# A change to a kernel

A Trainium2 kernel in raw Bass for eight cores. Each change is traced through the code before it is run; then its result is given, and at the end why.

## The inputs

From the reference program:

~~~python
kernel_name = 'mk_seq_postln_d1_jaxref_1024_6e1247'
def setup_inputs(seed: int = 0):
    np.random.seed(seed)
    _w = jnp.asarray
    def _L0_attn_setup():
        import jax, jax.numpy as jnp
        import numpy as np
        B, L, D = (4, 2048, 1024)
        S = 4096
        DV = 1024
        key = jax.random.key(seed)
        k1, k2, k3 = jax.random.split(key, 3)
        return {'inputs': jax.random.normal(k1, (B, L, D), dtype=jnp.float32), 'key_param_tokens': jax.random.normal(k2, (S, D), dtype=jnp.float32), 'value_param_tokens': jax.random.normal(k3, (S, DV), dtype=jnp.float32)}
    _L0_attn_in = _L0_attn_setup()
    def _L0_ffn_setup():
        import jax, jax.numpy as jnp
        import numpy as np
        B, S, D_MODEL, D_HIDDEN = (4, 2048, 1024, 4096)
        def act_quant(x):
            scale = 127.0 / jnp.clip(jnp.max(jnp.abs(x), axis=-1, keepdims=True), 1e-05)
            return jnp.clip(jnp.round(x * scale), -128, 127) / scale
        def weight_quant(w):
            scale = 1.0 / jnp.clip(jnp.mean(jnp.abs(w)), 1e-05)
            return jnp.clip(jnp.round(w * scale), -1, 1) / scale
        def bit_linear(x, w):
            xq = x + jax.lax.stop_gradient(act_quant(x) - x)
            wq = w + jax.lax.stop_gradient(weight_quant(w) - w)
            return jnp.einsum('bsd,hd->bsh', xq, wq)
        def depthwise_conv1d(x_bcl, w, b):
            y = jax.lax.conv_general_dilated(x_bcl, w, window_strides=(1,), padding=[(1, 1)], dimension_numbers=('NCH', 'OIH', 'NCH'), feature_group_count=x_bcl.shape[1])
            return y + b[None, :, None]
        key = jax.random.key(seed)
        ks = jax.random.split(key, 5)
        lim1 = 1.0 / np.sqrt(D_MODEL)
        lim2 = 1.0 / np.sqrt(D_HIDDEN)
        limc = 1.0 / np.sqrt(3.0)
        return {'x': jax.random.normal(ks[0], (B, S, D_MODEL), dtype=jnp.float32), 'w1': jax.random.uniform(ks[1], (D_HIDDEN, D_MODEL), jnp.float32, -lim1, lim1), 'conv_w': jax.random.uniform(ks[2], (D_HIDDEN, 1, 3), jnp.float32, -limc, limc), 'conv_b': jax.random.uniform(ks[3], (D_HIDDEN,), jnp.float32, -limc, limc), 'w2': jax.random.uniform(ks[4], (D_MODEL, D_HIDDEN), jnp.float32, -lim2, lim2)}
    _L0_ffn_in = _L0_ffn_setup()
    _d = {
        "L0_attn_inputs": _L0_attn_in["inputs"],
        "L0_attn_key_param_tokens": _L0_attn_in["key_param_tokens"],
        "L0_attn_value_param_tokens": _L0_attn_in["value_param_tokens"],
        "L0_ffn_w1": _L0_ffn_in["w1"],
        "L0_ffn_conv_w": _L0_ffn_in["conv_w"],
        "L0_ffn_conv_b": _L0_ffn_in["conv_b"],
        "L0_ffn_w2": _L0_ffn_in["w2"],
    }
    _x0 = _d["L0_attn_inputs"]
    _d["L0_attn_inputs"] = jax.random.normal(jax.random.fold_in(jax.random.key(seed), 1), (16, 2048, 1024), dtype=_x0.dtype)
    del _x0
    return _d
~~~

## The kernel

This version passes the check below.

~~~python
import contextlib
import numpy as np
import concourse.bass as bass
import concourse.mybir as mybir
from concourse.ap import AP
from concourse.bass_utils import run_bass_kernel_spmd
F32 = mybir.dt.float32
BF16 = mybir.dt.bfloat16
I32 = mybir.dt.int32
I16 = mybir.dt.int16
I8 = mybir.dt.int8
F8 = mybir.dt.float8e4
AF = mybir.ActivationFunctionType
ALU = mybir.AluOpType
AX = mybir.AxisListType
ENGINES = ("sync", "gpsimd", "vector", "scalar", "tensor")
MAGIC = 12582912.0
def W(*items):
    out = []
    for it in items:
        if it is None:
            continue
        if isinstance(it, tuple) and it and all(
                sub is None or isinstance(sub, tuple) for sub in it):
            for sub in it:
                if sub is not None and sub[1] > 0:
                    out.append(sub)
            continue
        s, v = it
        if v > 0:
            out.append((s, v))
    return tuple(out)
TRUNCATE_AT = None
class Sched:
    def __init__(self):
        self.streams = {e: [] for e in ENGINES}
        self.cnt = {}
        self.seq = 0
        self.sections = {}
    def mark(self, name):
        self.sections[name] = (self.seq, dict(self.cnt))
    def n(self, sem):
        return self.cnt.get(sem, 0)
    def cur(self, sem):
        return (sem, self.cnt.get(sem, 0))
    def op(self, eng, emit, waits=(), inc=None, inc_n=1):
        if inc is not None:
            self.cnt[inc] = self.cnt.get(inc, 0) + inc_n
        co = {}
        for s, v in waits:
            if co.get(s, -1) < v:
                co[s] = v
        self.streams[eng].append(
            (tuple(co.items()), emit, (inc, inc_n) if inc else None, self.seq))
        self.seq += 1
        return (inc, self.cnt[inc]) if inc else None
    def barrier(self):
        f = W(*[(s, v) for s, v in self.cnt.items()])
        for e in ENGINES:
            self.streams[e].append((f, None, None, self.seq))
        self.seq += 1
    def emit(self, block, sems):
        cutoff, fence = None, None
        if TRUNCATE_AT is not None:
            cutoff, fcnt = self.sections[TRUNCATE_AT]
            fence = W(*[(s, v) for s, v in fcnt.items()])
        def run(eng_obj, stream):
            waited = {}
            for waits, emitf, inc, seq in stream:
                if cutoff is not None and seq >= cutoff:
                    continue
                for s, v in waits:
                    if waited.get(s, -1) < v:
                        eng_obj.wait_ge(sems[s], v)
                        waited[s] = v
                if emitf is not None:
                    instr = emitf(eng_obj)
                    if inc is not None:
                        instr.then_inc(sems[inc[0]], inc[1])
            if fence is not None:
                for s, v in fence:
                    if waited.get(s, -1) < v:
                        eng_obj.wait_ge(sems[s], v)
        for name in ENGINES:
            getattr(block, name)((lambda st: (lambda e: run(e, st)))(self.streams[name]))
def build_core(D=1024, S=4096, H=4096, L=2048, Bc=2):
    TA = 512
    T = Bc * L
    d8, s32, h32 = D // 128, S // 128, H // 128
    nA = T // TA
    nT = TA // 128
    nW = T // TA
    nWq = L // TA
    sqrtS = float(np.float32(np.sqrt(S)))
    ndh = max(1, D // 512)
    dw = D // ndh
    nbn = max(1, D // 512)
    UW = 512
    NWT = 4
    nKc, nVc = 16, 16
    kc_w = S // nKc
    vc_n = s32 // nVc
    assert L % TA == 0 and T % TA == 0 and ndh == 2 and d8 == 8 and h32 == 32
    assert (H * D) & (H * D - 1) == 0
    nc = bass.Bass("TRN2", target_bir_lowering=False)
    x_in = nc.dram_tensor("x", [T, D], F32, kind="ExternalInput").ap()
    xT_in = nc.dram_tensor("xT", [nA, 128, d8 * TA], F32, kind="ExternalInput").ap()
    kT_in = nc.dram_tensor("kT", [nKc, 128, d8 * kc_w], F32, kind="ExternalInput").ap()
    v_in = nc.dram_tensor("v", [128, s32 * D], F32, kind="ExternalInput").ap()
    w1T_in = nc.dram_tensor("w1T", [D, H], F32, kind="ExternalInput").ap()
    w2T_in = nc.dram_tensor("w2T", [H, D], F32, kind="ExternalInput").ap()
    cwb_in = nc.dram_tensor("cwb", [H, 4], F32, kind="ExternalInput").ap()
    out_hbm = nc.dram_tensor("out", [T, D], F32, kind="ExternalOutput").ap()
    y_sc = nc.dram_tensor("y_sc", [T, D], F32, kind="Internal").ap()
    yqT_sc = nc.dram_tensor("yqT_sc", [D, T], BF16, kind="Internal").ap()
    w1T_sc = nc.dram_tensor("w1T_sc", [D, H], F8, kind="Internal").ap()
    w2T_sc = nc.dram_tensor("w2T_sc", [H, D], F8, kind="Internal").ap()
    outer = contextlib.ExitStack()
    sbuf = lambda name, shape, dt=F32: outer.enter_context(nc.sbuf_tensor(name, shape, dt))
    sem_names = (["pe", "ve", "ac", "gp", "qc", "qxT", "qw1", "qw2", "qt", "qh"]
                 + [f"qk{i}" for i in range(nKc)] + [f"qv{i}" for i in range(nVc)]
                 + [f"qx{i}" for i in range(3)] + [f"qy{i}" for i in range(3)]
                 + [f"qq{i}" for i in range(2)] + [f"qg{i}" for i in range(NWT)]
                 + [f"qs{i}" for i in range(2)] + [f"ql{i}" for i in range(2)]
                 + [f"qo{i}" for i in range(2)])
    sems = {s: outer.enter_context(nc.semaphore(s)) for s in sem_names}
    sc = Sched()
    O = sc.op
    pA = outer.enter_context(nc.psum_tensor("pA", [128, 2048], F32))
    pB = outer.enter_context(nc.psum_tensor("pB", [128, 1536], F32))
    pC = pB[:, 1024:1536]
    pDf = outer.enter_context(nc.psum_tensor("pD", [128, 512], F32))
    pD = pDf.bitcast(BF16)
    identb = sbuf("identb", [128, 128], BF16)
    identf = sbuf("identf", [128, 128], F32)
    ones_c = sbuf("ones_c", [128, 1], F32)
    ones_sq = sbuf("ones_sq", [128, 128], F32)
    ry_all = sbuf("ry_all", [128, T // 128], F32)
    R1 = sbuf("R1", [128, 16384], F32)
    R2 = sbuf("R2", [128, 16384], F32)
    R3 = sbuf("R3", [128, 8192], F32)
    mhalf = sbuf("mhalf", [128, 4], F32)
    cwb_sb = sbuf("cwb_sb", [128, h32 * 4], F32)
    wtot = sbuf("wtot", [128, 2], F32)
    wsc = sbuf("wsc", [128, 2], F32)
    mwv = sbuf("mwv", [128, 2], F32)
    m2s_col = sbuf("m2s_col", [128, 1], F32)
    def ident_init(g, buf):
        return g.affine_select(out=buf[:], in_=buf[:], compare_op=ALU.not_equal,
                               fill=1.0, base=0, pattern=[[-1, 128]],
                               channel_multiplier=1)
    pa = contextlib.ExitStack()
    asb = lambda name, shape, dt=F32: pa.enter_context(nc.sbuf_tensor(name, shape, dt))
    KT = R1.bitcast(BF16)
    W8 = R1.bitcast(F8)
    W1T = W8[:, 0:d8 * H]
    W2T = W8[:, d8 * H:d8 * H + h32 * D]
    V_sb = R2.bitcast(BF16)
    g_sb = R3.bitcast(BF16)
    xT_sb = asb("xT_sb", [128, d8 * TA], BF16)
    z = [asb(f"z{i}", [128, D], F32) for i in range(3)]
    qtmp = asb("qtmp", [128, D // 2], F32)
    yqb = [asb(f"yqb{i}", [128, D], BF16) for i in range(2)]
    yqT_sb = asb("yqT_sb", [128, D], BF16)
    sq = [asb(f"sq{i}", [128, TA], F32) for i in range(2)]
    acc = asb("acc", [128, TA], F32)
    wtmp = [asb(f"wtmp{i}", [128, UW], F32) for i in range(NWT)]
    wqi = asb("wqi", [128, UW], I16)
    wqb = [asb(f"wqb{i}", [128, UW], F8) for i in range(2)]
    nU1 = (d8 * H) // UW
    nU2 = (h32 * D) // UW
    wsum = asb("wsum", [128, nU1 + nU2], F32)
    rl2 = asb("rl2", [128, nT], F32)
    rl2a = asb("rl2a", [128, nT], F32)
    bnst = asb("bnst", [128, nbn * 6], F32)
    mv = asb("mv", [128, 2], F32)
    ve1 = asb("ve1", [128, 1], F32)
    rstd = asb("rstd", [128, 1], F32)
    am = asb("am", [128, 2], F32)
    def load_xT(i):
        return O("gpsimd", lambda g, i=i: g.dma_start(
            out=xT_sb[:], in_=xT_in[i]),
            W(last["xT"]), "qxT", 16)
    last = {k: None for k in ("xT", "mm1", "pC", "pD", "acc", "rl2", "y", "yqT", "ry", "mm2")}
    pA_free = [None] * 4
    pB_free = [None] * 2
    sq_free = [None] * 2
    z_free = [None] * 3
    yqb_free = [None] * 2
    yqTs_free = [None]
    xT_ok = load_xT(0)
    k_ok, v_ok = [], []
    for c in range(nKc):
        k_ok.append(O("gpsimd", lambda g, c=c: g.dma_start(
            out=KT[:, d8 * kc_w * c:d8 * kc_w * (c + 1)], in_=kT_in[c]),
            (), f"qk{c}", 16))
    O("gpsimd", lambda g: g.memset(identb[:], 0.0), (), "gp")
    O("gpsimd", lambda g: ident_init(g, identb), W(sc.cur("gp")), "gp")
    O("gpsimd", lambda g: g.memset(identf[:], 0.0), (), "gp")
    O("gpsimd", lambda g: ident_init(g, identf), W(sc.cur("gp")), "gp")
    for buf, val in ((ones_c, 1.0), (ones_sq, 1.0), (mhalf, -0.5)):
        O("gpsimd", lambda g, b=buf, v=val: g.memset(b[:], v), (), "gp")
    consts_ok = sc.cur("gp")
    for c in range(nVc):
        v_ok.append(O("gpsimd", lambda g, c=c: g.dma_start(
            out=V_sb[:, D * vc_n * c:D * vc_n * (c + 1)],
            in_=v_in[:, D * vc_n * c:D * vc_n * (c + 1)]),
            (), f"qv{c}", 16))
    O("sync", lambda s: s.dma_start(
        out=cwb_sb[:].rearrange("p (c k) -> p c k", c=h32),
        in_=cwb_in.rearrange("(c p) k -> p c k", p=128)), (), "qc", 16)
    cwb_ok = sc.cur("qc")
    x_ld = {}
    def load_x(n):
        b = n % 3
        x_ld[n] = O("gpsimd", lambda s, n=n, b=b: s.dma_start(
            out=z[b][:], in_=x_in[128 * n:128 * (n + 1), :]),
            W(z_free[b]), f"qx{b}", 16)
    units = ([(w1T_in, w1T_sc, r, cc, 0) for r in range(d8) for cc in range(H // UW)]
             + [(w2T_in, w2T_sc, r, cc, 1) for r in range(h32) for cc in range(D // UW)])
    nU = len(units)
    wst = {"ld": 0, "n": 0, "free": [None] * NWT, "qfree": [None] * 2, "scale_ok": None}
    w_ld = {}
    def issue_wload():
        u = wst["ld"]
        if u >= 2 * nU:
            return
        wst["ld"] += 1
        src, _, r, cc, _ = units[u % nU]
        b = u % NWT
        w_ld[u] = O("sync", lambda s, src=src, r=r, cc=cc, b=b: s.dma_start(
            out=wtmp[b][:], in_=src[128 * r:128 * (r + 1), UW * cc:UW * (cc + 1)]),
            W(wst["free"][b]), f"qg{b}", 16)
    sums_ok = [None, None]
    def mean_unit(u, on_act):
        b = u % NWT
        if on_act:
            O("scalar", lambda s: s.activation(
                wtmp[b][:], wtmp[b][:], AF.Abs, accum_out=wsum[:, u:u + 1]),
                W(w_ld.pop(u)), "ac")
            wst["free"][b] = sums_ok[0] = sc.cur("ac")
        else:
            O("vector", lambda v: v.reduce_sum(
                wsum[:, u:u + 1], wtmp[b][:], axis=AX.X, apply_absolute_value=True),
                W(w_ld.pop(u)), "ve")
            wst["free"][b] = sums_ok[1] = sc.cur("ve")
        issue_wload()
    def mean_finalize():
        O("vector", lambda v: v.reduce_sum(wtot[:, 0:1], wsum[:, 0:nU1], axis=AX.X),
          W(*sums_ok), "ve")
        O("vector", lambda v: v.reduce_sum(wtot[:, 1:2], wsum[:, nU1:nU1 + nU2], axis=AX.X),
          W(*sums_ok), "ve")
        O("tensor", lambda t: t.matmul(pC[:, 8:10], ones_sq[:], wtot[:],
                                       start=True, stop=True),
          W(sc.cur("ve"), consts_ok, last["pC"]), "pe")
        O("vector", lambda v: v.tensor_scalar(wtot[:], pC[:, 8:10], 1.0 / (H * D), 1e-5,
                                              ALU.mult, ALU.max), W(sc.cur("pe")), "ve")
        last["pC"] = sc.cur("ve")
        O("vector", lambda v: v.reciprocal(wsc[:], wtot[:]), W(sc.cur("ve")), "ve")
        wst["scale_ok"] = sc.cur("ve")
        O("vector", lambda v: v.reciprocal(mwv[:], wsc[:]), W(sc.cur("ve")), "ve")
        O("vector", lambda v: v.tensor_scalar(m2s_col[:], mwv[:, 1:2], 1.0 / 127.0, None,
                                              ALU.mult), W(sc.cur("ve")), "ve")
        wst["mw_ok"] = sc.cur("ve")
        wst["wq_col_ok"] = sc.cur("ve")
    def tern_unit(u):
        b, qb = u % NWT, u % 2
        _, dst, r, cc, col = units[u - nU]
        O("vector", lambda v, b=b, col=col: v.tensor_scalar(
            wqi[:], wtmp[b][:], wsc[:, col:col + 1], None, ALU.mult),
            W(w_ld.pop(u), wst["scale_ok"], sc.cur("ve")), "ve")
        O("vector", lambda v, qb=qb: v.tensor_scalar(
            wqb[qb][:], wqi[:], 1.0, -1.0, ALU.min, ALU.max, saturate=False),
            W(sc.cur("ve"), wst["qfree"][qb]), "ve")
        wst["free"][b] = sc.cur("ve")
        wst["qfree"][qb] = O("sync", lambda s, dst=dst, r=r, cc=cc, qb=qb: s.dma_start(
            out=dst[128 * r:128 * (r + 1), UW * cc:UW * (cc + 1)], in_=wqb[qb][:]),
            W(sc.cur("ve")), f"qs{qb}", 16)
        issue_wload()
    means = list(range(nU))
    terns = list(range(nU, 2 * nU))
    def wstep(n, on_act=False):
        for _ in range(n):
            if means:
                mean_unit(means.pop(0), on_act)
                if not means:
                    mean_finalize()
            elif terns:
                tern_unit(terns.pop(0))
    def emit_yq(n, q_ok):
        b = n % 2
        for j in range(d8):
            O("tensor", lambda t, j=j, b=b: t.transpose(
                pD[:, 128 * j:128 * (j + 1)],
                yqb[b][:, 128 * j:128 * (j + 1)], identb[:]),
                W(q_ok, last["pD"], consts_ok) if j == 0 else (),
                "pe" if j == d8 - 1 else None)
        yqb_free[b] = sc.cur("pe")
        O("vector", lambda v, b=b: v.tensor_copy(yqT_sb[:], pD[:]),
          W(sc.cur("pe"), yqTs_free[0]), "ve")
        last["pD"] = sc.cur("ve")
        yqTs_free[0] = O("gpsimd", lambda s, n=n, b=b: s.dma_start(
            out=yqT_sc.rearrange("(j p) t -> p j t", p=128)[:, :, 128 * n:128 * (n + 1)],
            in_=yqT_sb[:].rearrange("p (j t) -> p j t", j=d8)),
            W(sc.cur("ve")), "qq0", 16)
        last["yqT"] = None
    for n in range(3):
        load_x(n)
    wst["free"] = [v_ok[-1]] * NWT
    for _ in range(NWT):
        issue_wload()
    def kcol(ss, j):
        return d8 * kc_w * (128 * ss // kc_w) + kc_w * j + (128 * ss) % kc_w
    pend_yq = []
    later = []
    def ln1(n, tt, zb, ps, banks, mm_ok, rl2_ok):
        t = {}
        def evac():
            O("vector", lambda v: v.scalar_tensor_tensor(
                z[zb][:], ps, rl2[:, tt:tt + 1], z[zb][:],
                ALU.mult, ALU.add), W(mm_ok, rl2_ok, x_ld.pop(n)), "ve")
            t["z"] = sc.cur("ve")
            for free, k in banks:
                free[k] = t["z"]
        def stats():
            for bb in range(nbn):
                O("vector", lambda v, bb=bb: v.bn_stats(
                    bnst[:, 6 * bb:6 * (bb + 1)], z[zb][:, 512 * bb:512 * (bb + 1)]),
                    W(t["z"]), "ve")
        def aggr():
            O("vector", lambda v: v.bn_aggr(mv[:], bnst[:]), W(sc.cur("ve")), "ve")
            O("vector", lambda v: v.tensor_scalar(ve1[:], mv[:, 1:2], 1e-5, None, ALU.add),
              W(sc.cur("ve")), "ve")
            t["mv"] = sc.cur("ve")
            t["rstd"] = O("gpsimd", lambda g: g.tensor_tensor(
                rstd[:], ve1[:], mhalf[:, 0:1], ALU.pow),
                W(sc.cur("ve"), consts_ok), "gp")
        def norm():
            O("vector", lambda v: v.tensor_scalar(
                z[zb][:], z[zb][:], mv[:, 0:1], rstd[:], ALU.subtract, ALU.mult),
                W(t["rstd"], t["z"], t["mv"]), "ve")
            t["y"] = sc.cur("ve")
            t["st"] = O("gpsimd", lambda s: s.dma_start(
                out=y_sc[128 * n:128 * (n + 1), :], in_=z[zb][:]),
                W(t["y"]), f"qy{zb}", 16)
        def maxabs():
            O("vector", lambda v: v.reduce_max(
                am[:, 0:1], z[zb][:], axis=AX.X, apply_absolute_value=True), W(t["y"]), "ve")
        def scales():
            O("vector", lambda v: v.tensor_scalar(am[:, 0:1], am[:, 0:1], 1e-5, None, ALU.max),
              W(sc.cur("ve")), "ve")
            am_ok = sc.cur("ve")
            O("vector", lambda v: v.reciprocal(am[:, 1:2], am[:, 0:1]), W(am_ok), "ve")
            O("vector", lambda v: v.tensor_scalar(
                ry_all[:, n:n + 1], am[:, 0:1], 1.0 / 127.0, None, ALU.mult),
                W(am_ok), "ve")
            O("vector", lambda v: v.tensor_scalar(am[:, 1:2], am[:, 1:2], 127.0, None, ALU.mult),
              W(sc.cur("ve")), "ve")
            t["am"] = sc.cur("ve")
        def quant1(hh):
            sl = slice(512 * hh, 512 * (hh + 1))
            O("vector", lambda v: v.tensor_scalar(
                qtmp[:], z[zb][:, sl], am[:, 1:2], MAGIC, ALU.mult, ALU.add),
                W(sc.cur("ve"), t["am"]), "ve")
            O("vector", lambda v: v.tensor_scalar(
                yqb[n % 2][:, sl], qtmp[:], MAGIC, None, ALU.subtract),
                W(sc.cur("ve"), yqb_free[n % 2]), "ve")
        def done():
            quant1(1)
            z_free[zb] = (t["st"], sc.cur("ve"))
            if n + 3 < nA * nT:
                load_x(n + 3)
            pend_yq.append((n, sc.cur("ve")))
        return [evac, stats, aggr, norm, maxabs, scales, lambda: quant1(0), done]
    def row_norms():
        for c in range(nT):
            O("tensor", lambda t, c=c: t.matmul(
                pC[:, c:c + 1], acc[:, 128 * c:128 * (c + 1)], ones_c[:],
                start=True, stop=True),
                W(acc_ok, last["pC"], consts_ok) if c == 0 else (),
                "pe" if c == nT - 1 else None)
        last["acc"] = sc.cur("pe")
        O("vector", lambda v: v.tensor_scalar(
            rl2a[:], pC[:, 0:nT], 1.0 / S, None, ALU.mult),
            W(sc.cur("pe"), last["rl2"]), "ve")
        last["pC"] = sc.cur("ve")
        last["rl2"] = O("gpsimd", lambda g: g.tensor_tensor(
            rl2[:], rl2a[:], mhalf[:, 0:nT], ALU.pow),
            W(sc.cur("ve"), consts_ok), "gp")
        return last["rl2"]
    def mm2(dst, tt, h, k, free):
        O("tensor", lambda t: t.matmul(
            dst, g_sb[:, k * TA + 128 * tt:k * TA + 128 * (tt + 1)],
            V_sb[:, k * D + dw * h:k * D + dw * (h + 1)],
            start=(k == 0), stop=(k == s32 - 1)),
            W(g_ok[k], v_ok[k // vc_n], free if k == 0 else None),
            "pe" if k == s32 - 1 else None)
    for i in range(nA):
        g_ok = []
        for ss in range(s32):
            b = ss % 2
            lo = 512 * b
            for j in range(d8):
                O("tensor", lambda t, ss=ss, j=j, lo=lo: t.matmul(
                    pB[:, lo:lo + TA],
                    KT[:, kcol(ss, j):kcol(ss, j) + 128],
                    xT_sb[:, j * TA:(j + 1) * TA],
                    start=(j == 0), stop=(j == d8 - 1)),
                    W(xT_ok, k_ok[(128 * ss) // kc_w], pB_free[b]) if j == 0 else (),
                    "pe" if j == d8 - 1 else None)
            mm_ok = sc.cur("pe")
            O("scalar", lambda s, ss=ss, lo=lo: s.activation(
                g_sb[:, ss * TA:(ss + 1) * TA], pB[:, lo:lo + TA], AF.Gelu),
                W(mm_ok, last["mm2"] if ss == 0 and i > 0 else None), "ac")
            pB_free[b] = sc.cur("ac")
            g_ok.append(sc.cur("ac"))
            O("scalar", lambda s, ss=ss, b=b: s.activation(
                sq[b][:], g_sb[:, ss * TA:(ss + 1) * TA], AF.Square),
                W(sc.cur("ac"), sq_free[b]), "ac")
            if ss == 0:
                O("vector", lambda v, b=b: v.tensor_copy(acc[:], sq[b][:]),
                  W(sc.cur("ac"), last["acc"]), "ve")
            else:
                O("vector", lambda v, b=b: v.tensor_tensor(acc[:], acc[:], sq[b][:], ALU.add),
                  W(sc.cur("ac"), acc_ok), "ve")
            acc_ok = sc.cur("ve")
            sq_free[b] = acc_ok
            if later:
                later.pop(0)()
            elif i > 0 and (means or ss % 2 or i == nA - 1):
                wstep(1)
            if ss % 8 == 5 and pend_yq:
                emit_yq(*pend_yq.pop(0))
        while later:
            later.pop(0)()
        last["xT"] = sc.cur("pe")
        if i + 1 < nA:
            xT_ok = load_xT(i + 1)
        if i == 0:
            places = [(pA[:, 0:512], pA[:, 512:1024]), (pA[:, 1024:1536], pA[:, 1536:2048]),
                      (pB[:, 0:512], pB[:, 512:1024])]
            pB_old = (pB_free[0], pB_free[1])
            m_ok = {}
            for k in range(s32):
                for tt in range(3):
                    for h in range(ndh):
                        mm2(places[tt][h], tt, h, k, pB_old if tt == 2 else None)
                    m_ok[tt] = sc.cur("pe")
                if k == 3:
                    rl2_ok = row_norms()
            parts = [ln1(tt, tt, tt, ps, banks, m_ok[tt], rl2_ok) for tt, ps, banks in (
                (0, pA[:, 0:D], ((pA_free, 0), (pA_free, 1))),
                (1, pA[:, 1024:1024 + D], ((pA_free, 2), (pA_free, 3))),
                (2, pB[:, 0:D], ((pB_free, 0), (pB_free, 1))))]
            for p in parts:
                p[0]()
            for step in parts[0][1:]:
                step()
            later += parts[1][1:] + parts[2][1:]
        for tt in range(3 if i == 0 else 0, nT):
            n = i * nT + tt
            zb = n % 3
            b0 = 0 if i == 0 else 2 * (tt % 2)
            for h in range(ndh):
                for k in range(s32):
                    mm2(pA[:, 512 * (b0 + h):512 * (b0 + h) + dw], tt, h, k, pA_free[b0 + h])
                mm_ok = sc.cur("pe")
                if h == 0 and len(pend_yq) == 2:
                    emit_yq(*pend_yq.pop(0))
                if tt == 0 and h == 0:
                    rl2_ok = row_norms()
            steps = ln1(n, tt, zb, pA[:, 512 * b0:512 * b0 + D],
                        ((pA_free, b0), (pA_free, b0 + 1)), mm_ok, rl2_ok)
            if tt == nT - 1 and i + 1 < nA:
                wstep(8, True)
                later += steps
                continue
            for q, step in enumerate(steps):
                step()
                if i > 0 and q in (2, 7):
                    wstep(3 if means else 1 + (q == 2), True)
        last["mm2"] = sc.cur("pe")
    wstep(len(terns))
    while pend_yq:
        emit_yq(*pend_yq.pop(0))
    lastmm1 = last["xT"]
    w1_free = W(lastmm1, wst["qfree"][0], wst["qfree"][1])
    w1_ok = O("sync", lambda s: s.dma_start(
        out=W1T[:, 0:d8 * H].rearrange("p (j h) -> p j h", j=d8),
        in_=w1T_sc.rearrange("(j p) h -> p j h", p=128)), w1_free, "qw1", 16)
    w2_ok = O("sync", lambda s: s.dma_start(
        out=W2T[:].rearrange("p (c d) -> p c d", c=h32),
        in_=w2T_sc.rearrange("(c p) d -> p c d", p=128)), w1_free, "qw2", 16)
    pa.close()
    sc.barrier()
    hc = R2
    hcp = hc[:].rearrange("p (c t e) -> p c e t", c=h32 // 2, e=2)
    hct = hc[:].rearrange("p (c t e) -> p t c e", c=h32 // 2, e=2)
    hq = R3.bitcast(BF16)
    nH = 2 * (nW - 1)
    yqTw = sbuf("yqTw", [128, d8 * TA], BF16)
    yqh = sbuf("yqh", [128, d8 * nH], BF16)
    corr = sbuf("corr", [128, nW * h32 * 2], F32)
    Sh = sbuf("Sh", [128, nH], F32)
    shd = sbuf("shd", [128, nH], F32)
    ryw = sbuf("ryw", [128, T // 128], F32)
    S_sb = [sbuf(f"S_sb{i}", [128, TA], F32) for i in range(2)]
    htr = [sbuf(f"htr{i}", [128, TA + 2], F32) for i in range(3)]
    ca = [sbuf(f"ca{i}", [128, TA], F32) for i in range(3)]
    ct = sbuf("ct", [128, TA], F32)
    runmax = sbuf("runmax", [128, TA], F32)
    pm = sbuf("pm", [128, TA], F32)
    diag = pm
    qi = [sbuf(f"qi{i}", [128, 2048], I8) for i in range(2)]
    yw = [sbuf(f"yw{i}", [128, D], F32) for i in range(2)]
    am4 = sbuf("am4", [128, nT], F32)
    s24 = sbuf("s24", [128, nT], F32)
    rh2 = [sbuf(f"rh2{i}", [128, nT], F32) for i in range(2)]
    bst = sbuf("bst", [128, 12], F32)
    mvb = sbuf("mvb", [128, 2], F32)
    veb = sbuf("veb", [128, 1], F32)
    rsb = sbuf("rsb", [128, 1], F32)
    nmr = sbuf("nmr", [128, 1], F32)
    fr = {"yqTw": None, "S0": None, "S1": None, "pD": None, "diag": None, "red": None,
          "hq0": None, "hq1": None, "nmr": None, "rsb": None, "ct": None}
    ms_free = [None, None, None]
    htr_free = [None] * 3
    ca_free = [None] * 3
    hc_free = [None] * h32
    qi_free = [None] * 2
    pA_free = [None, None]
    yw_free = [None, None]
    yl = {}
    S_ok, yq_ok, s2_ok, rh2_ok = {}, {}, {}, {}
    hq_ok = {}
    D1_tok, add_tok = {}, {}
    def load_window(w):
        yq_ok[w] = O("sync", lambda s, w=w: s.dma_start(
            out=yqTw[:].rearrange("p (j t) -> p j t", j=d8),
            in_=yqT_sc.rearrange("(j p) t -> p j t", p=128)[:, :, TA * w:TA * (w + 1)]),
            W(fr["yqTw"]), "qt", 16)
    def load_y(n):
        yl[n] = O("sync", lambda s, n=n: s.dma_start(
            out=yw[n % 2][:], in_=y_sc[128 * n:128 * (n + 1), :]),
            W(yw_free[n % 2]), f"ql{n % 2}", 16)
    def diag_of(src, ready):
        O("vector", lambda v: v.tensor_tensor(
            diag[:].rearrange("p (c t) -> p c t", c=nT),
            identf[:].unsqueeze(1).to_broadcast([128, nT, 128]),
            src.unsqueeze(2).to_broadcast([128, nT, 128]), ALU.mult),
            W(ready, fr["diag"]), "ve")
        return sc.cur("ve")
    def rows_to_all(dst_psum, free_tok, ready):
        fr["diag"] = O("tensor", lambda t: t.matmul(dst_psum, ones_sq[:], diag[:],
                                                    start=True, stop=True),
                       W(ready, free_tok), "pe")
        return fr["diag"]
    def s_prep_a(w):
        return diag_of(ryw[:, nT * w:nT * (w + 1)], ryw_ok)
    def s_prep_b(w, ready):
        ok = rows_to_all(pDf[:], fr["pD"], ready)
        S_ok[w] = O("scalar", lambda s: s.activation(S_sb[w % 2][:], pDf[:], AF.Copy),
                    W(ok, fr[f"S{w % 2}"]), "ac")
        fr["pD"] = S_ok[w]
    load_window(0)
    for n in range(2):
        load_y(n)
    for b in range(1, nW):
        O("sync", lambda s, b=b: s.dma_start(
            out=yqh[:].rearrange("p (j e) -> p j e", j=d8)[:, :, 2 * b - 2:2 * b],
            in_=yqT_sc.rearrange("(j p) t -> p j t", p=128)[:, :, TA * b - 1:TA * b + 1]),
            (), "qh", 16)
    yqh_ok = sc.cur("qh")
    O("vector", lambda v: v.tensor_scalar(ryw[:], ry_all[:], mwv[:, 0:1], None, ALU.mult),
      W(wst["mw_ok"]), "ve")
    ryw_ok = sc.cur("ve")
    O("vector", lambda v: v.memset(corr[:], 0.0), (), "ve")
    for i in range(3):
        O("vector", lambda v, i=i: v.memset(htr[i][:], 0.0), (), "ve")
    zero_ok = sc.cur("ve")
    O("vector", lambda v: v.tensor_scalar(
        shd[:, 0:nH:2], ryw[:, nT - 1:T // 128 - 1:nT], identf[:, 127:128], None, ALU.mult),
        W(ryw_ok), "ve")
    O("vector", lambda v: v.tensor_scalar(
        shd[:, 1:nH:2], ryw[:, nT:T // 128:nT], identf[:, 0:1], None, ALU.mult),
        W(ryw_ok), "ve")
    for b in range(nWq, nW, nWq):
        O("vector", lambda v, b=b: v.memset(shd[:, 2 * b - 2:2 * b], 0.0),
          W(sc.cur("ve")), "ve")
    O("tensor", lambda t: t.matmul(pDf[:, 0:nH], ones_sq[:], shd[:], start=True, stop=True),
      W(sc.cur("ve")), "pe")
    O("vector", lambda v: v.tensor_copy(Sh[:], pDf[:, 0:nH]), W(sc.cur("pe")), "ve")
    sh_ok = sc.cur("ve")
    fr["pD"] = sh_ok
    s_prep_b(0, s_prep_a(0))
    hl_ok = [None] * h32
    corr_w = corr[:].rearrange("p (w c e q) -> p w c e q", w=nW, e=2, q=2)
    def m3(w, c):
        b = c % 2
        lo = 512 * (c % 3)
        for j in range(d8):
            O("tensor", lambda t, c=c, j=j, lo=lo: t.matmul(
                pB[:, lo:lo + TA],
                W1T[:, j * H + 128 * c:j * H + 128 * (c + 1)],
                yqTw[:, j * TA:(j + 1) * TA], start=(j == 0), stop=(j == d8 - 1)),
                W(yq_ok[w], w1_ok, ms_free[c % 3]) if j == 0 else (),
                "pe" if j == d8 - 1 else None)
        ok = sc.cur("pe")
        if w == 0:
            for j in range(d8):
                O("tensor", lambda t, c=c, j=j: t.matmul(
                    pA[:, 1024 + 512 * b:1024 + 512 * b + nH],
                    W1T[:, j * H + 128 * c:j * H + 128 * (c + 1)],
                    yqh[:, j * nH:(j + 1) * nH], start=(j == 0), stop=(j == d8 - 1)),
                    W(yqh_ok, hl_ok[c - 2] if c >= 2 else None) if j == 0 else (),
                    "pe" if j == d8 - 1 else None)
        hok = sc.cur("pe")
        if c == h32 - 1:
            fr["yqTw"] = ok
        hb = c % 3
        O("vector", lambda v, lo=lo, hb=hb: v.tensor_tensor(
            htr[hb][:, 1:TA + 1], pB[:, lo:lo + TA], S_sb[w % 2][:], ALU.mult),
            W(ok, S_ok[w], htr_free[hb], zero_ok), "ve")
        ms_free[c % 3] = sc.cur("ve")
        D1_tok[c] = sc.cur("ve")
        if c == h32 - 1:
            fr[f"S{w % 2}"] = sc.cur("ve")
        if w == 0:
            o = 1024 + 512 * b
            for e, tap, w0 in ((0, 0, 1), (1, 2, 0)):
                hl_ok[c] = O("vector", lambda v, c=c, e=e, tap=tap, w0=w0, o=o:
                             v.scalar_tensor_tensor(
                                 corr_w[:, w0:w0 + nW - 1, c // 2, e, c % 2],
                                 pA[:, o + e:o + nH:2],
                                 cwb_sb[:, 4 * c + tap:4 * c + tap + 1], Sh[:, e:nH:2],
                                 ALU.mult, ALU.mult),
                             W(hok, sh_ok, zero_ok, cwb_ok), "ve")
            if c == h32 - 1:
                pA_free[1] = sc.cur("ve")
    def tap_mid(c):
        return c % 3 == 1
    def taps(c):
        hb, cb2 = c % 3, c % 3
        O("scalar", lambda s: s.activation(
            ca[cb2][:], htr[hb][:, 0:TA], AF.Identity,
            scale=cwb_sb[:, 4 * c:4 * c + 1], bias=cwb_sb[:, 4 * c + 3:4 * c + 4]),
            W(D1_tok[c], cwb_ok, ca_free[cb2]), "ac")
        a1 = sc.cur("ac")
        O("scalar", lambda s: s.activation(
            hcp[:, c // 2, c % 2, :], htr[hb][:, 2:TA + 2], AF.Identity,
            scale=cwb_sb[:, 4 * c + 2:4 * c + 3], bias=0.0),
            W(hc_free[c]), "ac")
        if tap_mid(c):
            O("scalar", lambda s: s.activation(
                ct[:], htr[hb][:, 1:TA + 1], AF.Identity,
                scale=cwb_sb[:, 4 * c + 1:4 * c + 2], bias=0.0),
                W(fr["ct"]), "ac")
        return a1, sc.cur("ac")
    def add_taps(c, a1, a2):
        hb, cb2 = c % 3, c % 3
        d2 = None
        if not tap_mid(c):
            d2 = O("vector", lambda v: v.scalar_tensor_tensor(
                ca[cb2][:], htr[hb][:, 1:TA + 1], cwb_sb[:, 4 * c + 1:4 * c + 2], ca[cb2][:],
                ALU.mult, ALU.add), W(a1, D1_tok[c]), "ve")
        htr_free[hb] = (d2, a2)
        slot = hcp[:, c // 2, c % 2, :]
        add_tok[c] = O("gpsimd", lambda g: g.tensor_tensor(slot, ca[cb2][:], slot, ALU.add),
                       W(d2, a2), "gp")
        ca_free[cb2] = add_tok[c]
        if tap_mid(c):
            add_tok[c] = O("gpsimd", lambda g: g.tensor_tensor(slot, ct[:], slot, ALU.add),
                           W(add_tok[c]), "gp")
            fr["ct"] = add_tok[c]
    silu_tok = {}
    def silu(w, c0, nc_):
        edge = hc[:].rearrange("p (c t e) -> p c t e", e=2, t=TA)[
            :, c0 // 2:(c0 + nc_) // 2, 0:TA:TA - 1, :]
        e_ok = O("gpsimd", lambda g: g.tensor_tensor(
            edge, corr_w[:, w, c0 // 2:(c0 + nc_) // 2, :, :], edge, ALU.add),
            W(add_tok[c0 + nc_ - 1], hl_ok[c0 + nc_ - 1]), "gp")
        silu_tok[c0 + nc_] = O("scalar", lambda s: s.activation(
            hc[:, TA * c0:TA * (c0 + nc_)], hc[:, TA * c0:TA * (c0 + nc_)], AF.Silu),
            W(e_ok), "ac")
    def part_max(c0, nc_, t0, t1, dst):
        O("vector", lambda v: v.tensor_reduce(
            dst[:, t0:t1], hct[:, t0:t1, c0 // 2:(c0 + nc_) // 2, :], axis=AX.XY, op=ALU.max,
            apply_absolute_value=True),
            W(silu_tok[c0 + nc_], fr["red"], fr["diag"], sc.cur("ve")), "ve")
    def join_max():
        O("vector", lambda v: v.tensor_tensor(runmax[:], pm[:], runmax[:], ALU.max),
          W(sc.cur("ve")), "ve")
    def finals_b(w, red_ok):
        for c in range(nT):
            O("tensor", lambda t, c=c: t.transpose(
                pDf[:, 128 * c:128 * (c + 1)], runmax[:, 128 * c:128 * (c + 1)], identf[:]),
                W(red_ok, fr["pD"]) if c == 0 else (), "pe" if c == nT - 1 else None)
        fr["red"] = sc.cur("pe")
        O("vector", lambda v: v.reduce_max(
            am4[:], pDf[:].rearrange("p (c t) -> p c t", c=nT), axis=AX.X),
            W(sc.cur("pe")), "ve")
        fr["pD"] = sc.cur("ve")
        O("vector", lambda v: v.tensor_scalar(am4[:], am4[:], 1e-5, None, ALU.max),
          W(sc.cur("ve")), "ve")
        am_ok = sc.cur("ve")
        O("vector", lambda v: v.reciprocal(s24[:], am4[:]), W(am_ok), "ve")
        O("vector", lambda v: v.tensor_scalar(s24[:], s24[:], 127.0, None, ALU.mult),
          W(sc.cur("ve")), "ve")
        s24_ok = sc.cur("ve")
        d_ok = diag_of(s24[:], s24_ok)
        O("vector", lambda v, w=w: v.tensor_scalar(
            rh2[w % 2][:], am4[:], m2s_col[:], None, ALU.mult), W(am_ok), "ve")
        rh2_ok[w] = sc.cur("ve")
        return d_ok
    def finals_c(w, ready):
        s2_ok[w] = rows_to_all(pDf[:], fr["pD"], ready)
    NG = 8
    def quant(w, half, g):
        k = (half * (h32 // NG) + g) % 2
        hw = TA // 2
        o = hw * half
        src = hcp[:, NG // 2 * g:NG // 2 * (g + 1), :, o:o + hw]
        dst = hq[:].rearrange("p (c t) -> p c t", c=h32)[:, NG * g:NG * (g + 1), o:o + hw]
        O("vector", lambda v, k=k, src=src, o=o: v.tensor_tensor(
            qi[k][:].rearrange("p (c e t) -> p c e t", c=NG // 2, e=2), src,
            pDf[:, o:o + hw].unsqueeze(1).unsqueeze(1).to_broadcast([128, NG // 2, 2, hw]),
            ALU.mult),
            W(s2_ok[w], qi_free[k]), "ve")
        d5 = sc.cur("ve")
        if half == 1:
            for c in range(NG * g, NG * (g + 1)):
                hc_free[c] = d5
            fr["pD"] = d5
        qi_free[k] = O("scalar", lambda s, k=k, dst=dst: s.activation(
            dst, qi[k][:].rearrange("p (c t) -> p c t", c=NG), AF.Copy),
            W(d5, fr[f"hq{half}"]), "ac")
        hq_ok[(w, half, g)] = qi_free[k]
    due = []
    def mm4(w, tt, k):
        pr = tt % 2
        half = tt // 2
        for h in range(ndh):
            O("tensor", lambda t, k=k, h=h, tt=tt, pr=pr: t.matmul(
                pA[:, 1024 * pr + 512 * h:1024 * pr + 512 * (h + 1)],
                hq[:, TA * k + 128 * tt:TA * k + 128 * (tt + 1)],
                W2T[:, D * k + dw * h:D * k + dw * (h + 1)],
                start=(k == 0), stop=(k == h32 - 1)),
                W(hq_ok[(w, half, k // NG)], w2_ok,
                  pA_free[pr] if k == 0 else None) if h == 0 else (),
                "pe" if k == h32 - 1 and h == ndh - 1 else None)
        if k == h32 - 1:
            if tt % 2 == 1:
                fr[f"hq{half}"] = sc.cur("pe")
            due.extend(ln2(w, tt, sc.cur("pe")))
    def ln2(w, tt, mm_ok):
        n = nT * w + tt
        pr, yb = tt % 2, n % 2
        t = {}
        def evac():
            O("vector", lambda v: v.scalar_tensor_tensor(
                yw[yb][:], pA[:, 1024 * pr:1024 * pr + D], rh2[w % 2][:, tt:tt + 1], yw[yb][:],
                ALU.mult, ALU.add), W(mm_ok, rh2_ok[w], yl.pop(n)), "ve")
            pA_free[pr] = sc.cur("ve")
        def stats():
            ev = sc.cur("ve")
            for bb in range(2):
                O("vector", lambda v, bb=bb: v.bn_stats(
                    bst[:, 6 * bb:6 * (bb + 1)], yw[yb][:, 512 * bb:512 * (bb + 1)]),
                    W(ev), "ve")
        def aggr():
            O("vector", lambda v: v.bn_aggr(mvb[:], bst[:]), W(sc.cur("ve")), "ve")
            t["mv"] = sc.cur("ve")
            O("vector", lambda v: v.tensor_scalar(veb[:], mvb[:, 1:2], 1e-5, None, ALU.add),
              W(t["mv"]), "ve")
            t["rs"] = O("gpsimd", lambda g: g.tensor_tensor(
                rsb[:], veb[:], mhalf[:, 0:1], ALU.pow), W(sc.cur("ve"), fr["rsb"]), "gp")
        def norm():
            O("vector", lambda v: v.scalar_tensor_tensor(
                nmr[:], mvb[:, 0:1], -1.0, rsb[:], ALU.mult, ALU.mult),
                W(t["rs"], t["mv"], fr["nmr"]), "ve")
            o_ok = O("scalar", lambda s: s.activation(
                yw[yb][:], yw[yb][:], AF.Identity, scale=rsb[:], bias=nmr[:]),
                W(sc.cur("ve"), t["rs"]), "ac")
            fr["rsb"] = fr["nmr"] = o_ok
            yw_free[yb] = O("sync", lambda s: s.dma_start(
                out=out_hbm[128 * n:128 * (n + 1), :], in_=yw[yb][:]), W(o_ok), f"qo{yb}", 16)
            if n + 2 < nW * nT:
                load_y(n + 2)
        return [evac, stats, aggr, norm]
    def step_due(n=1):
        for _ in range(n):
            if due:
                due.pop(0)()
    def take(mm, n):
        for _ in range(n):
            if mm:
                mm4(*mm.pop(0))
    for w in range(-1, nW):
        mm = [(w, tt, k) for tt in range(nT) for k in range(h32)] if w >= 0 else []
        halves = [0, 1, 2, 3] if w >= 0 else []
        if w + 1 == nW:
            take(mm, 8)
            for g in halves:
                quant(w, 1, g)
                take(mm, 8)
                step_due()
            while mm:
                take(mm, 8)
                step_due()
            step_due(len(due))
            break
        w1 = w + 1
        prev = []
        if halves:
            quant(w, 1, halves.pop(0))
        for c in range(h32):
            if c < 4:
                take(mm, 8)
            elif c >= 6:
                take(mm, 1 + (c % 2))
            m3(w1, c)
            prev.append((c,) + taps(c))
            if len(prev) == 3:
                add_taps(*prev.pop(0))
            if c >= 6 and c % 4 == 2:
                silu(w1, c - 6, 4)
            if c in (12, 20, 28):
                part_max(c - 12, 8, 0, TA // 2, runmax if c == 12 else pm)
            if c in (13, 21, 29):
                part_max(c - 13, 8, TA // 2, TA, runmax if c == 13 else pm)
                if c > 13:
                    join_max()
            if c % 2 == 1 and halves:
                quant(w, 1, halves.pop(0))
            if c == 9 and w1 + 1 < nW:
                s_ready = s_prep_a(w1 + 1)
            if c == 10 and w1 + 1 < nW:
                s_prep_b(w1 + 1, s_ready)
            if c >= 2:
                step_due()
        silu(w1, 28, 2)
        add_taps(*prev.pop(0))
        add_taps(*prev.pop(0))
        silu(w1, 30, 2)
        if w1 + 1 < nW:
            load_window(w1 + 1)
        part_max(24, 4, 0, TA, pm)
        join_max()
        take(mm, 8)
        part_max(28, 2, 0, TA, pm)
        join_max()
        step_due(2)
        part_max(30, 2, 0, TA, pm)
        join_max()
        take(mm, 20)
        d_ok = finals_b(w1, sc.cur("ve"))
        take(mm, 8)
        finals_c(w1, d_ok)
        step_due(2)
        take(mm, 12)
        quant(w1, 0, 0)
        step_due(1)
        quant(w1, 0, 1)
        step_due(1)
        take(mm, len(mm))
        quant(w1, 0, 2)
        step_due(1)
        quant(w1, 0, 3)
    sc.streams["sync"].append((W(sc.cur("qo0"), sc.cur("qo1")), None, None, sc.seq))
    sc.seq += 1
    with nc.Block() as block:
        sc.emit(block, sems)
    outer.close()
    return nc
_NC_CACHE = {}
def get_program(key=(1024, 4096, 4096, 2048, 2)):
    if key not in _NC_CACHE:
        _NC_CACHE[key] = build_core(*key)
    return _NC_CACHE[key]
def kernel(L0_attn_inputs, L0_attn_key_param_tokens, L0_attn_value_param_tokens,
           L0_ffn_w1, L0_ffn_conv_w, L0_ffn_conv_b, L0_ffn_w2):
    x = np.ascontiguousarray(np.asarray(L0_attn_inputs, dtype=np.float32))
    k = np.asarray(L0_attn_key_param_tokens, dtype=np.float32)
    v = np.ascontiguousarray(np.asarray(L0_attn_value_param_tokens, dtype=np.float32))
    w1 = np.asarray(L0_ffn_w1, dtype=np.float32)
    w2 = np.asarray(L0_ffn_w2, dtype=np.float32)
    S, D = k.shape
    kT = np.ascontiguousarray(k.reshape(16, S // 16, D // 128, 128).transpose(0, 3, 2, 1)
                              .reshape(16, 128, -1))
    v = np.ascontiguousarray(v.reshape(S // 128, 128, D).transpose(1, 0, 2).reshape(128, -1))
    w1T = np.ascontiguousarray(w1.T)
    w2T = np.ascontiguousarray(w2.T)
    cw = np.asarray(L0_ffn_conv_w, dtype=np.float32).reshape(-1, 3)
    cb = np.asarray(L0_ffn_conv_b, dtype=np.float32).reshape(-1, 1)
    cwb = np.ascontiguousarray(np.concatenate([cw, cb], axis=1))
    B, L, D = x.shape
    ncores = 8
    bc = B // ncores
    nc_prog = get_program((D, k.shape[0], w1.shape[0], L, bc))
    in_maps = []
    for c in range(ncores):
        xc = np.ascontiguousarray(x[bc * c:bc * (c + 1)].reshape(bc * L, D))
        in_maps.append({
            "x": xc,
            "xT": np.ascontiguousarray(xc.reshape(bc * L // 512, 512, D // 128, 128)
                                       .transpose(0, 3, 2, 1).reshape(bc * L // 512, 128, -1)),
            "kT": kT, "v": v, "w1T": w1T, "w2T": w2T, "cwb": cwb,
        })
    res = run_bass_kernel_spmd(nc_prog, in_maps, core_ids=list(range(ncores)))
    out = np.concatenate(
        [r["out"].reshape(bc, L, D) for r in res.results], axis=0)
    return out
~~~

## The check

Each version is built for the chip and then run in the instruction-level simulator with its race detector on. The run must end, and the outputs must be finite and agree with the reference within bounds. A version can fail by a data race, a semaphore race, a deadlock, NaN or inf, wrong values, a read of memory that it has not written, or a refusal by the build. The simulator fills memory that was never written with NaN and refuses most reads of bytes that still belong to an earlier tile.

## Change 1, to the kernel above

~~~diff
--- before.py
+++ after.py
@@ -122,7 +122,8 @@
                  + [f"qx{i}" for i in range(3)] + [f"qy{i}" for i in range(3)]
                  + [f"qq{i}" for i in range(2)] + [f"qg{i}" for i in range(NWT)]
                  + [f"qs{i}" for i in range(2)] + [f"ql{i}" for i in range(2)]
-                 + [f"qo{i}" for i in range(2)])
+                 + [f"qo{i}" for i in range(2)]
+                 + [f"qi{i}" for i in range(2)])
     sems = {s: outer.enter_context(nc.semaphore(s)) for s in sem_names}
     sc = Sched()
     O = sc.op
@@ -638,7 +639,9 @@
             if c == h32 - 1:
                 pA_free[1] = sc.cur("ve")
     def tap_mid(c):
-        return c % 3 == 1
+        return c % 2 == 1 and c < h32 - 2
+    def all_vector(c):
+        return c == h32 - 1
     def taps(c):
         hb, cb2 = c % 3, c % 3
         O("scalar", lambda s: s.activation(
@@ -646,6 +649,8 @@
             scale=cwb_sb[:, 4 * c:4 * c + 1], bias=cwb_sb[:, 4 * c + 3:4 * c + 4]),
             W(D1_tok[c], cwb_ok, ca_free[cb2]), "ac")
         a1 = sc.cur("ac")
+        if all_vector(c):
+            return a1, a1
         O("scalar", lambda s: s.activation(
             hcp[:, c // 2, c % 2, :], htr[hb][:, 2:TA + 2], AF.Identity,
             scale=cwb_sb[:, 4 * c + 2:4 * c + 3], bias=0.0),
@@ -663,8 +668,14 @@
             d2 = O("vector", lambda v: v.scalar_tensor_tensor(
                 ca[cb2][:], htr[hb][:, 1:TA + 1], cwb_sb[:, 4 * c + 1:4 * c + 2], ca[cb2][:],
                 ALU.mult, ALU.add), W(a1, D1_tok[c]), "ve")
+        slot = hcp[:, c // 2, c % 2, :]
+        if all_vector(c):
+            add_tok[c] = O("vector", lambda v: v.scalar_tensor_tensor(
+                slot, htr[hb][:, 2:TA + 2], cwb_sb[:, 4 * c + 2:4 * c + 3], ca[cb2][:],
+                ALU.mult, ALU.add), W(d2, hc_free[c]), "ve")
+            htr_free[hb] = ca_free[cb2] = add_tok[c]
+            return
         htr_free[hb] = (d2, a2)
-        slot = hcp[:, c // 2, c % 2, :]
         add_tok[c] = O("gpsimd", lambda g: g.tensor_tensor(slot, ca[cb2][:], slot, ALU.add),
                        W(d2, a2), "gp")
         ca_free[cb2] = add_tok[c]
@@ -676,9 +687,10 @@
     def silu(w, c0, nc_):
         edge = hc[:].rearrange("p (c t e) -> p c t e", e=2, t=TA)[
             :, c0 // 2:(c0 + nc_) // 2, 0:TA:TA - 1, :]
-        e_ok = O("gpsimd", lambda g: g.tensor_tensor(
+        eng, sem = ("vector", "ve") if all_vector(c0 + nc_ - 1) else ("gpsimd", "gp")
+        e_ok = O(eng, lambda g: g.tensor_tensor(
             edge, corr_w[:, w, c0 // 2:(c0 + nc_) // 2, :, :], edge, ALU.add),
-            W(add_tok[c0 + nc_ - 1], hl_ok[c0 + nc_ - 1]), "gp")
+            W(add_tok[c0 + nc_ - 2], add_tok[c0 + nc_ - 1], hl_ok[c0 + nc_ - 1]), sem)
         silu_tok[c0 + nc_] = O("scalar", lambda s: s.activation(
             hc[:, TA * c0:TA * (c0 + nc_)], hc[:, TA * c0:TA * (c0 + nc_)], AF.Silu),
             W(e_ok), "ac")
@@ -731,9 +743,14 @@
             for c in range(NG * g, NG * (g + 1)):
                 hc_free[c] = d5
             fr["pD"] = d5
-        qi_free[k] = O("scalar", lambda s, k=k, dst=dst: s.activation(
-            dst, qi[k][:].rearrange("p (c t) -> p c t", c=NG), AF.Copy),
-            W(d5, fr[f"hq{half}"]), "ac")
+        if half == 0:
+            qi_free[k] = O("scalar", lambda s: s.activation(
+                dst, qi[k][:].rearrange("p (c t) -> p c t", c=NG), AF.Copy),
+                W(d5, fr["hq0"]), "ac")
+        else:
+            qi_free[k] = O("gpsimd", lambda g: g.dma_start(
+                out=dst, in_=qi[k][:].rearrange("p (c t) -> p c t", c=NG)),
+                W(d5, fr["hq1"]), f"qi{k}", 16)
         hq_ok[(w, half, g)] = qi_free[k]
     due = []
     def mm4(w, tt, k):
@@ -775,8 +792,8 @@
             t["rs"] = O("gpsimd", lambda g: g.tensor_tensor(
                 rsb[:], veb[:], mhalf[:, 0:1], ALU.pow), W(sc.cur("ve"), fr["rsb"]), "gp")
         def norm():
-            O("vector", lambda v: v.scalar_tensor_tensor(
-                nmr[:], mvb[:, 0:1], -1.0, rsb[:], ALU.mult, ALU.mult),
+            O("vector", lambda v: v.tensor_scalar(
+                nmr[:], mvb[:, 0:1], rsb[:], -1.0, ALU.mult, ALU.mult),
                 W(t["rs"], t["mv"], fr["nmr"]), "ve")
             o_ok = O("scalar", lambda s: s.activation(
                 yw[yb][:], yw[yb][:], AF.Identity, scale=rsb[:], bias=nmr[:]),
@@ -816,27 +833,27 @@
         for c in range(h32):
             if c < 4:
                 take(mm, 8)
-            elif c >= 6:
-                take(mm, 1 + (c % 2))
+            elif c >= 6 and c % 4 != 3:
+                take(mm, 1)
             m3(w1, c)
+            if len(prev) == 2:
+                add_taps(*prev.pop(0))
             prev.append((c,) + taps(c))
-            if len(prev) == 3:
-                add_taps(*prev.pop(0))
             if c >= 6 and c % 4 == 2:
                 silu(w1, c - 6, 4)
-            if c in (12, 20, 28):
-                part_max(c - 12, 8, 0, TA // 2, runmax if c == 12 else pm)
-            if c in (13, 21, 29):
-                part_max(c - 13, 8, TA // 2, TA, runmax if c == 13 else pm)
+            if c in (12, 20, 27):
+                part_max(c // 8 * 8 - 8, 8, 0, TA // 2, runmax if c == 12 else pm)
+            if c in (13, 21, 28):
+                part_max(c // 8 * 8 - 8, 8, TA // 2, TA, runmax if c == 13 else pm)
                 if c > 13:
                     join_max()
             if c % 2 == 1 and halves:
                 quant(w, 1, halves.pop(0))
-            if c == 9 and w1 + 1 < nW:
+            if c == 7 and w1 + 1 < nW:
                 s_ready = s_prep_a(w1 + 1)
             if c == 10 and w1 + 1 < nW:
                 s_prep_b(w1 + 1, s_ready)
-            if c >= 2:
+            if 2 <= c < 28:
                 step_due()
         silu(w1, 28, 2)
         add_taps(*prev.pop(0))
@@ -846,13 +863,14 @@
             load_window(w1 + 1)
         part_max(24, 4, 0, TA, pm)
         join_max()
-        take(mm, 8)
+        take(mm, 20)
         part_max(28, 2, 0, TA, pm)
         join_max()
-        step_due(2)
+        step_due()
         part_max(30, 2, 0, TA, pm)
         join_max()
-        take(mm, 20)
+        step_due()
+        take(mm, 36)
         d_ok = finals_b(w1, sc.cur("ve"))
         take(mm, 8)
         finals_c(w1, d_ok)
~~~

### Trace

**Step 1. The hunks in order.**
- `sem_names` gains `qi0`, `qi1`: 60 semaphores become 62.
- `tap_mid` becomes odd c below 30; `all_vector` is c = 31.
- `taps(31)` stops after the first ACT tap. `add_taps(31)` writes its hc slot on the vector engine.
- `silu` waits on two `add_tok` entries. Its edge add moves to vector for the call ending at 31.
- `quant` half 1 copies `qi[k]` to `hq` by a gpsimd DMA (int8 to bf16) instead of ACT.
- `nmr` uses `tensor_scalar`.
- The window loop has new `take` counts, `add_taps` before `taps`, shifted `part_max`, `s_prep_a` at c = 7, and `step_due` only for 2 <= c < 28.
- The tail has new `take` and `step_due` counts.

**Step 2. Does the new pop order leave `prev` as the tail expects?** At c = 2, `prev` is [0,1]; 0 is popped, then 2 appended. At c = 17, 15 is popped. At c = 31, 29 is popped, leaving [30,31]. `silu(w1,28,2)` needs `add_tok[28]` (emitted at c = 30) and `add_tok[29]` (c = 31). Both exist, and the two tail pops are 30 and 31. In the loop, `silu(c-6,4)` at c = 6 needs `add_tok[2]` and `add_tok[3]`, emitted at c = 4 and 5.

**Step 3. Can the single `ct` be overwritten early?** Users are now 1, 3, ..., 29, a spacing of two. `taps(3)` waits on `fr["ct"]`, and `add_taps(1)` sets that at c = 3, before `taps(3)`, because the pop moved above. The old order would have left it stale; this one does not. In the next window, `taps(1)` sees the token of 29.
`htr` and `ca` rotate by three. `m3(c)` needs the release by `add_taps(c-3)`, emitted at c-1. For a mid tap, `htr_free` is `(None, a2)`, with a2 the third ACT read, so all three reads are covered.

**Step 4. Channel 31 on vector.** `d2` waits on `a1`, and the slot write has `W(d2, hc_free[c])`. `hc_free[31]` is the vector token of `quant(w,1,3)`, emitted at c = 5. The write reads `htr[1]` and `ca[1]`, both then released by the ve token; the ACT read of `htr[1]` is covered because `d2` waited on it. Operands are SBUF fp32 with a `[128,1]` scalar, which vector accepts. The next window's `ca[1]` writer, `taps(1)`, waits on this ve token.
The edge add for 30 and 31 now runs on vector. Slot 30 comes from gpsimd, slot 31 from vector. A wait on `add_tok[31]` alone would miss slot 30, but the added `add_tok[c0 + nc_ - 2]` supplies the gp token. Shapes are [128,1,2,2] on both sides. Silu waits on `e_ok` from ve. That ordering holds.

**Step 5. The casting DMA.** The Trainium skill's DMA page allows a dtype cast only on the gpsimd (software) path, and this one is issued there. Source is [128,8,256] int8; destination is [128,8,256] bf16 with channel step 512, partitions in dim 0. Integers up to 127 are exact in bf16.
Could two increments share `qi0` in flight? Half 1 gives k = 0,1,0,1. The g = 2 vector write to `qi[0]` waits on `qi_free[0]`, i.e. `qi0` >= 16, and its DMA waits on `d5`. So the first DMA lands before the second starts. Then `quant(w1,0,0)` waits on `qi0` >= 32 before rewriting `qi[0]`; its ACT copy returns an ac token for the next write of `qi[0]`. In-flight sharing is excluded, which the DMA page warns against.
`hq` half 1 is last read by PE at tt = 3 of the previous window. `fr["hq1"]` is set when mm index 127 is taken, before this quant, and the DMA waits on it. PE waits on `hq_ok[(w,1,g)]` with the full 16 multiple. Half 0 columns are disjoint.

**Step 6. Are the `pA_free` tokens fresh under the new `take` counts?** mm has 128 entries, 32 per tt. c = 0..3 takes 32. From c = 6 to 31, 26 trips less 7 with c % 4 == 3 give 19, total 51. The tail's 20 gives 71; 36 gives 107; 8 gives 115; 12 gives 127; the last take is 1.
Window 0: tt 0 ends at c = 3, and its four steps pop at c = 3..6. tt 1 ends inside take(20), where tt 2 also starts; `pA_free[0]` came from the evac at c = 3. The next `step_due()` pops evac of tt 1, the following one pops stats, and only then does take(36) start tt 3 at index 96. Fresh.
After `finals_c`, aggr and norm of tt 1 pop. Evac, stats and aggr of tt 2 pop around the quants. Left over: norm2, evac3, stats3, aggr3, norm3.

**Step 7. The carried queue.** Next window, tt 0 at c = 0 uses `pA_free[0]` from evac2, already emitted. norm2 pops at c = 2, evac3 at c = 3. tt 1 begins at c = 6, after evac3. evac0 pops at c = 7 and norm0 at c = 10, so the queue is empty well before 28.
In the last window, tt 1 starts in the take reaching 40, after evac3 at the second step. tt 2 starts in the take reaching 72, after evac0 at 56. tt 3 starts in the take reaching 104, after evac1 at 88. `fr["hq0"]` needs index 63 before `quant(w1,0,0)`: 127 are taken.

**Step 8. Maxima and diag.** `c // 8 * 8 - 8` gives 0 at 12 and 13, 8 at 20 and 21, 16 at 27 and 28. `silu_tok[24]` is set at c = 26, before 27. The tail covers 24–27, 28–29 and 30–31, so every channel is reduced once.
`diag` aliases `pm`. `s_prep_a` at c = 7 writes it; PE reads it at c = 10; `pm` is next written at c = 20 with `fr["diag"]` in the wait. The previous PE reader, `finals_c`, is in `fr["diag"]` at c = 7. pDf is written only at c = 10, after the half 1 quants at c <= 5.

**Step 9. The rest.** `nmr` has a pointer scalar `rsb[:]` then immediate -1.0; `quant1` pairs a pointer and an immediate the same way, and the product is unchanged up to sign order. Every wait names a token already emitted, so emission order satisfies all waits and no cycle can form. The semaphore and the SBUF tensor are both named `qi0`; the Trainium skill does not say whether those names share a space, and no printed line joins them. 62 semaphores are under the 256 on the core, of which some are reserved.

**Step 10. Forecast.** No unordered access, stale token or missing write was found. The riskiest new access is the DMA into `hq` half 1, closed by `W(d5, fr["hq1"])` on entry and `hq_ok` on exit; second is the vector edge add, closed by the extra `add_tok`. The residual doubt is the shared name and the int8 cast. The forecast is a pass.

Verdict before the run: it passes the check (chance of passing: 87 in 100).

### Result

The version passed the check.

## Why change 1 passed

A near version failed with a data race:

~~~text
RaceCondition: Single-core race (core 0)
READ(R2) without proper synchronization with prior op WRITE(R2) which is Pool instruction #241, but this READ is only synchronized with Pool instructions through #237.
Prior Instruction I-1429 :  PL TensorTensor out=[dt.float32@R2_set+15360:[[16384, 128], [2, 512]]] in=[dt.float32@ca0_set:[[512, 128], [1, 512]], dt.float32@R2_set+15360:[[16384, 128], [2, 512]]] op=AluOpType.add  update:S[gp]++1
Current Instruction I-5381 : DVE TensorTensor out=[dt.float32@R2_set+15360:[[16384, 128], [1022, 2], [1, 2]]] in=[dt.float32@corr_set+60:[[512, 128], [1, 4]], dt.float32@R2_set+15360:[[16384, 128], [1022, 2], [1, 2]]] op=AluOpType.add  update:S[ve]++1
~~~

From that version to this one:

~~~diff
--- before.py
+++ after.py
@@ -691,5 +691,5 @@
         e_ok = O(eng, lambda g: g.tensor_tensor(
             edge, corr_w[:, w, c0 // 2:(c0 + nc_) // 2, :, :], edge, ALU.add),
-            W(add_tok[c0 + nc_ - 1], hl_ok[c0 + nc_ - 1]), sem)
+            W(add_tok[c0 + nc_ - 2], add_tok[c0 + nc_ - 1], hl_ok[c0 + nc_ - 1]), sem)
         silu_tok[c0 + nc_] = O("scalar", lambda s: s.activation(
             hc[:, TA * c0:TA * (c0 + nc_)], hc[:, TA * c0:TA * (c0 + nc_)], AF.Silu),
@@ -842,9 +842,9 @@
             if c >= 6 and c % 4 == 2:
                 silu(w1, c - 6, 4)
-            if c in (11, 19, 27):
-                part_max(c - 11, 8, 0, TA // 2, runmax if c == 11 else pm)
-            if c in (12, 20, 28):
-                part_max(c - 12, 8, TA // 2, TA, runmax if c == 12 else pm)
-                if c > 12:
+            if c in (12, 20, 27):
+                part_max(c // 8 * 8 - 8, 8, 0, TA // 2, runmax if c == 12 else pm)
+            if c in (13, 21, 28):
+                part_max(c // 8 * 8 - 8, 8, TA // 2, TA, runmax if c == 13 else pm)
+                if c > 13:
                     join_max()
             if c % 2 == 1 and halves:
~~~

The riskiest point is the edge add over channels 30 and 31, now on vector. Slot 30 is finished by a gpsimd add counted on `gp`; slot 31 is finished by a vector add counted on `ve`. Two engines therefore produce the range that one instruction reads, and here neither add's token covers both. The line that keeps it right is `W(add_tok[c0 + nc_ - 2], add_tok[c0 + nc_ - 1], hl_ok[c0 + nc_ - 1]), sem)`.

Of the two `add_tok` entries, the near version waited only on `add_tok[c0 + nc_ - 1]`, a `ve` token for this call. Its message names the pair: the Pool add at `R2_set+15360`, which is 512 * 30, reading `ca0` (30 % 3 = 0), and the DVE edge add at the same offset. The read needed Pool instruction #241, but was synchronized only through #237. The added `gp` token supplies exactly that.

In the kernel before the change, the edge add ran on gpsimd and `add_tok[31]` was a `gp` count later than that of channel 30, so one token sufficed.

The deciding rule comes from the message, and the Trainium skill's overview agrees: engines run independently and order only through semaphores. The chip itself was not run.

The trace in hindsight. The forecast was right. Step 4 decided it: it says a wait on `add_tok[31]` alone "would miss slot 30", which is the near version's fault, and names the added token. Step 9 left open whether the shared name `qi0` matters, and step 10 left open the int8 cast; the pass settles both for the builder and simulator, not for a chip.

To carry over. When one of several producers of a range moves to another engine, check that each consumer of the range waits on a token from every producing engine, or on one whose instruction had itself waited for the others, since a later count on one semaphore alone no longer covers them.
